# A change to a kernel

A Trainium2 kernel in raw Bass. Each change is traced through the code before it is run; then its result is given, and at the end why.

## The inputs

From the reference program:

~~~python
kernel_name = 'mk_early_fusion_d1_tok_img256_r4_99dbb0'
~~~

The reference program's inputs, by name, type and shape:

~~~text
x: float32 [128, 128, 64, 3]
txt: float32 [128, 77, 64]
L0_tok_ln0_g: float32 [192]
L0_tok_ln0_b: float32 [192]
L0_tok_ln1_g: float32 [128]
L0_tok_ln1_b: float32 [128]
L0_tok_conv1_w: float32 [128, 128, 5, 3]
L0_tok_conv1_b: float32 [128]
L0_tok_conv2_w: float32 [128, 128, 5, 2]
L0_tok_conv2_b: float32 [128]
L0_tok_conv3_w: float32 [256, 128, 5, 2]
L0_tok_conv3_b: float32 [256]
L0_tok_out_w: float32 [128, 64]
L0_tok_out_b: float32 [64]
L0_attn_Wq: float32 [64, 64]
L0_attn_bq: float32 [64]
L0_attn_Wk: float32 [64, 64]
L0_attn_bk: float32 [64]
L0_attn_Wv: float32 [64, 64]
L0_attn_bv: float32 [64]
L0_attn_Wg: float32 [64, 192]
L0_attn_bg: float32 [192]
L0_attn_input_bias: float32 [64]
L0_attn_norm_scale: float32 [64]
L0_ffn_gate_w: float32 [64, 16]
L0_ffn_gate_b: float32 [16]
L0_ffn_w1: float32 [16, 64, 128]
L0_ffn_b1: float32 [16, 128]
L0_ffn_w2: float32 [16, 128, 64]
L0_ffn_b2: float32 [16, 64]
L0_ffn_gamma: float32 [64]
L0_ffn_beta: float32 [64]
~~~

## The kernel

This version passes the check below. Parts that the changes do not touch are left out, as marked.

~~~python
import concourse.bass as bass
from concourse import mybir
from contextlib import ExitStack
F32 = mybir.dt.float32
F16 = mybir.dt.float16
I32 = mybir.dt.int32
U32 = mybir.dt.uint32
ALU = mybir.AluOpType
ACT = mybir.ActivationFunctionType
AX = mybir.AxisListType
class Chain:
    def __init__(self, eng, sem):
        self.eng, self.sem, self.n = eng, sem, 0
# ... lines 14 to 32 left out
def plan(sizes, NG):
# ... lines 34 to 50 left out
    while chunk_close < len(chunks):
        assert t < 60
        for point in POINTS:
            if point[0] == "m":
                here = t * PLACES + int(point[1:])
                for _ in range(2 if NG <= t < NG + 3 and here % PLACES in (6, 8, 9) else 1):
                    x = next_q if next_q < NQ and open_from.get(seg_of_slot[next_q].no, 1 << 30) <= here else None
                    if x is None and hid_q is None and out_q is None:
# ... lines 59 to 63 left out
                    if out_q is not None:
                        out_place[out_q] = here
                    out_q, hid_q = hid_q, x
                    if x is not None:
# ... lines 68 to 75 left out
            else:
# ... lines 77 to 92 left out
                def gather():
                    nonlocal room, chunk_gather
                    while room > 1 and chunk_gather < len(chunks):
                        c = chunk_gather
                        s, lo, hi = chunks[c]
                        last = out_place.get(s.slot0 + s.slots - 1)
                        at = hi - gather_left[c]
                        if last is None or last > t * PLACES + (0, 6, 10, 11)[gap]:
# ... lines 101 to 103 left out
                        if any(closed_at.get(z, (99, 0)) > (t, gap) for z in buffer if z < c and buffer[z] == buffer[c]):
# ... lines 105 to 119 left out
    step_of = {x: k for k, (_, x, _) in enumerate(steps) if x is not None}
    moved, act_weights, results, which, used_by, before = {}, {}, {}, [], {}, []
    late_slot = next((s.slot0 for s in segs if s.routed >= LATE), NQ)
    for q in range(NQ):
# ... lines 124 to 126 left out
        before.append(used_by.get(r))
        used_by[r] = q
        def after(k, earliest):
            return max((step_place[k], k) if k is not None else (0, -1), (earliest, -1))
        load = after(step_of.get(q - 2), opened - 1)
        if q < late_slot:
            weight = after(step_of.get(q - 1), opened - 2)
        else:
            weight = after(None, routed * PLACES + (6 if routed < NG + 3 else 0) + q - seg_of_slot[q].slot0)
            if before[q] is not None:
# ... lines 137 to 144 left out
        else:
            moved.setdefault(step_place.get(k + 1, out_place[q] + 1), []).append((k + 1, 1, q))
# ... lines 147 to 149 left out
    places = (at_place, moved, act_weights, results)
    return segs, chunks, seg_of_slot, steps, places, moves, (closes, finishes), (which, before, shared), buffer, open_from, t
WRING, MORE = 4, 8
SIZES = (1,) * 16
PATTERNS = 12 + len(set(SIZES))
def build(nc, a, out):
# ... lines 156 to 160 left out
    S = T + T2
# ... lines 162 to 165 left out
    with ExitStack() as ctx:
        def sb(name, shape, dt=F32):
            return ctx.enter_context(nc.sbuf_tensor(name, shape, dt))
        def sem(name):
            return ctx.enter_context(nc.semaphore(name))
# ... lines 171 to 216 left out
        for n, place in (("h", "wv"), ("sq", "lf"), ("sq_b", "li"), ("rs", "nq"), ("pos", "nq"), ("cum", "nq"),
                         ("den", "vT"), ("rs_b", "vT"), ("o_log", "xn"), ("u1", "xn2")):
            A[n] = A[place]
# ... lines 220 to 242 left out
        E, F, D_ = 16, 128, 64
        QR = 4 * 128
        SEGS, CHUNKS, SEG_OF, STEPS, AT, MOVES, (CLOSE, FINISH), (WHICH, BEFORE, SHARED), BUFFER, OPEN_FROM, TURNS = plan(SIZES, NG)
        STEPS_AT, MOVED_AT, ACT_WEIGHTS_AT, RESULTS_AT = AT
# ... lines 247 to 251 left out
        XRING, ORING = 3, 4
# ... lines 253 to 258 left out
        before = sb("before", [128, 128])
# ... lines 260 to 273 left out
        experts = [sb(f"expert{k}", [128, 4, 257])[:, :, :] for k in range(WRING)]
        for room in (*full, x_room):
            experts.append(room[:, 0:4 * 257].rearrange("p (n f) -> p n f", n=4))
        for room in (act1, act2, act3):
            experts.append(room[:, :, :, :, :].rearrange("p h w b j -> p (h w b j)").bitcast(F32)[:, 0:4 * 257].rearrange("p (n f) -> p n f", n=4))
        for room in (w_hi[3], w_lo[3]):
            experts.append(room[:, :].bitcast(F32)[:, 0:4 * 257].rearrange("p (n f) -> p n f", n=4))
        xT = sb("xT", [128, 256])
        hid = [sb(f"hid{k}", [128, 4, 128]) for k in range(2)]
        o_tiles = [sb(f"o_tile{k}", [128, 4, D_]) for k in range(ORING)]
# ... lines 284 to 293 left out
        out_rows = out.rearrange("b t f -> (b t) f")
        def halves2(name):
            return flat(name).rearrange("p (c n) -> p c n", c=2)
        weights_loaded = [None] + [sem(f"weights_loaded{k}") for k in (1, 2, 3, 4)]
        gains_loaded = sem("gains_loaded")
        biases_loaded = sem("biases_loaded")
        x_loaded = sem("x_loaded")
        patterns_made = sem("patterns_made")
        conv_weights_hi_made = sem("conv_weights_hi_made")
        conv_weights_lo_made = sem("conv_weights_lo_made")
        dve_step_done = sem("dve_step_done")
        act_step_done = sem("act_step_done")
        variance_ready = [sem(f"var_ready{k}") for k in range(4)]
        inv_dev_ready = [sem(f"rstd_ready{k}") for k in range(4)]
        out_variance_ready = sem("out_variance_ready")
        out_inv_dev_ready = sem("out_inv_dev_ready")
        shift_ready = [sem(f"shift_ready{k}") for k in range(4)]
        shifted = [sem(f"shifted{k}") for k in range(4)]
        norm_ready = [sem(f"full_ready{k}") for k in range(4)]
        norm_hi_ready = [sem(f"hi_ready{k}") for k in range(4)]
        norm_lo_ready = [sem(f"lo_ready{k}") for k in range(4)]
        conv_done = [None] + [sem(f"conv_done{k}") for k in (1, 2, 3)]
        relu_done = [None] + [sem(f"relu_done{k}") for k in (1, 2, 3)]
        result_turned = sem("result_turned")
        turned_result_copied = sem("turned_result_copied")
        token_product_done = sem("token_product_done")
        tokens_ready = sem("tokens_ready")
        rows_zeroed = sem("rows_zeroed")
        logits_loaded = sem("logits_loaded")
        counts_made = sem("counts_made")
        offsets_made = sem("offsets_made")
        offsets_read = sem("offsets_read")
        gate_difference_made = sem("gate_difference_made")
        gate_exp_made = sem("gate_exp_made")
        slots_made = sem("slots_made")
        tile_experts_made = sem("tile_experts_made")
        rows_loaded = [sem(f"rows_loaded{k}") for k in range(2)]
        rows_scattered = [sem(f"rows_scattered{k}") for k in range(2)]
        x_tile_loaded = [sem(f"x_tile_loaded{k}") for k in range(XRING)]
        expert_loaded = [sem(f"expert_loaded{k}") for k in range(WRING + MORE)]
        x_tile_turned = sem("x_tile_turned")
        turned_tile_copied = sem("turned_tile_copied")
# ... lines 336 to 342 stand in the diff
        chunk_added = sem("chunk_added")
        stream_loaded = sem("stream_loaded")
        chunk_done = sem("chunk_done")
        chunk_stored = sem("chunk_stored")
        text_loaded = sem("text_loaded")
        attn_weights_loaded = sem("attn_weights_loaded")
        attn_columns_loaded = sem("attn_columns_loaded")
        attn_weights_zeroed = sem("attn_weights_zeroed")
        attn_constants_made = sem("attn_constants_made")
        filled = {n: sem("filled_" + n) for n in ("cx1", "var1", "f", "i", "k", "v", "q", "o", "sc", "den", "vt", "hacc",
                                                  "ms", "cx3", "var3", "tm", "lg")}
        (squares1_ready, inv_dev1_ready, xn_ready, forget_log_made, log_forget_ready, input_exp_made,
         log_input_ready, keys_ready, values_ready, queries_ready, output_gate_ready, running_max_ready,
         forget_arg_made, forget_scale_ready, input_arg_made, input_scale_ready, weight_arg_made, weight_ready,
         block_decay_arg_made, block_decay_ready, weighted_values_ready, n_times_q_ready, masked_scores_ready, turned_values_copied,
         log_denominator_ready, exponent_steps_made, factor_ready, attention_out_ready, out_squares_ready,
         inv_rms_ready, new_stream_ready, squares3_ready, inv_dev3_ready, xn2_ready, logits_ready,
         tokens_saved) = (sem(n) for n in (
            "squares1_ready", "inv_dev1_ready", "xn_ready", "forget_log_made", "log_forget_ready", "input_exp_made",
            "log_input_ready", "keys_ready", "values_ready", "queries_ready", "output_gate_ready", "running_max_ready",
            "forget_arg_made", "forget_scale_ready", "input_arg_made", "input_scale_ready", "weight_arg_made", "weight_ready",
            "block_decay_arg_made", "block_decay_ready", "weighted_values_ready", "n_times_q_ready", "masked_scores_ready", "turned_values_copied",
            "log_denominator_ready", "exponent_steps_made", "factor_ready", "attention_out_ready", "out_squares_ready",
            "inv_rms_ready", "new_stream_ready", "squares3_ready", "inv_dev3_ready", "xn2_ready", "logits_ready",
            "tokens_saved",
            ))
        token_rows_copied = sem("token_rows_copied")
        block = ctx.enter_context(nc.Block())
        COLS = (3, 3, 2, 2)
        def source(k, b):
            if k == 0:
                return x_in[:, b, :].rearrange("p (j w) -> p w j", w=3)
            return h_relu[k][:, :, b, :] if k < 3 else h_relu[3][:, b, :, :]
        def full_of(k):
            w = COLS[k]
            f = full[k % 2][:, 0:w * GB * J]
            return f.rearrange("p (w b j) -> p w b j", w=w, b=GB) if k < 3 else f.rearrange("p (b w j) -> p w b j", w=w, b=GB)
        def halves(k, h):
            if k == 3:
                return res[:, h].rearrange("p b (w j) -> p w b j", w=2)
            return (act1, act2, act3)[k][:, h, :, :, 2:2 + J]
        def columns(t, k):
            return t.rearrange("p (w j) -> p w j", w=COLS[k])
        def whole(k):
            if k == 0:
                return x_in.rearrange("p b (j w) -> p w b j", w=3)
            return h_relu[k][:, :, :, :] if k < 3 else h_relu[3][:, :, :, :].rearrange("p b w j -> p w b j")
        def gains(k, table):
            w = COLS[k]
            return table[k][:, :].rearrange("p (w j) -> p w j", w=w).unsqueeze(2).to_broadcast([128, w, GB, J])
        SEQ = (("c10", 0, relu_done[1], 3, 1), ("m0",), ("turned", 2, turned_result_copied, 1, 1),
               ("hacc0", 3, attention_out_ready, 2, 1), ("m1",), ("hacc1", 3, attention_out_ready, 2, 2), ("m2",),
               ("tok", 2, tokens_ready, 2, 2), ("c11", 0, relu_done[1], 3, 2), ("m3",), ("ms", 3, act_step_done, 0, 0),
               ("cx1", 2, act_step_done, 0, 0), ("m4",), ("ct",), ("c12", 0, relu_done[1], 3, 3), ("var1", 2, act_step_done, 0, 0),
               ("cx3", 3, act_step_done, 0, 0), ("m5",), ("c30", 1, relu_done[3], 2, 1), ("var3", 3, act_step_done, 0, 0), ("m6",),
               ("f", 2, act_step_done, 0, 0), ("i", 2, act_step_done, 0, 0), ("k", 2, keys_ready, 1, 1),
               ("m7",), ("c31", 1, relu_done[3], 2, 2),
               ("tm0", 3, token_rows_copied, 2, 1), ("tm1", 3, token_rows_copied, 2, 2), ("lg", 3, logits_ready, 1, 1), ("m8",),
               ("v", 2, values_ready, 1, 1), ("q", 2, queries_ready, 1, 1), ("o", 2, act_step_done, 0, 0), ("c20", 0, relu_done[2], 2, 1), ("m9",),
               ("sc0", 2, masked_scores_ready, 4, 1), ("sc1", 2, masked_scores_ready, 4, 2), ("m10",), ("ct_last",),
               ("sc2", 2, masked_scores_ready, 4, 3), ("sc3", 2, masked_scores_ready, 4, 4),
               ("c21", 0, relu_done[2], 2, 2), ("den", 2, act_step_done, 0, 0), ("m11",), ("vt", 2, turned_values_copied, 1, 1))
        PLACE, FREED, READ_AT, free_when = {}, {}, {}, {}
        ring_at = {"conv": 0, "double": 0}
        def place(name, g, sem_, count):
            kind, ring = ("conv", conv_bank) if name[0] == "c" and name[1] in "123" else ("double", double)
            tile = ring[ring_at[kind] % len(ring)]
            if sem_ is act_step_done:
                count = (name, g)
            key = (kind, ring_at[kind] % len(ring))
            ring_at[kind] += 1
            PLACE[name, g], FREED[name, g] = tile, free_when.get(key)
            free_when[key] = (sem_, count)
        def routed_at(t, last):
            return [s for s in SEGS if (s.routed == t + 1 == NG + 3 if last else s.routed == t < NG + 3)]
        for t in range(TURNS):
            for name, *about in SEQ:
                if name[0] == "m" and name != "ms":
# ... lines 421 to 427 stand in the diff
                            place("step", k, turned_tile_copied, x_ + 1)
                elif name in ("ct", "ct_last"):
                    for s in routed_at(t, name == "ct_last"):
                        place("ct", s.no, offsets_read, s.no + 1)
                else:
                    lag, sem_, per, nth = about
                    if 0 <= t - lag < NG:
                        place(name, t - lag, sem_, per * (t - lag) + nth)
        taken = iter(list(PLACE))
        def take(pe, name, g):
            assert next(taken) == (name, g), (name, g)
            if FREED[name, g]:
                sem_, count = FREED[name, g]
                pe.wait_ge(sem_, READ_AT[count] if sem_ is act_step_done else count)
            return PLACE[name, g]
        def on(g):
            return 0 <= g < NG
        def wait(eng, s, count):
            if count > 0:
                eng.wait_ge(s, count)
        def places(t, k):
            return PLACES * t + k
        def scattered(s):
            return 32 * sum(z.width for z in SEGS if z.no <= s.no and z.no % 2 == s.no % 2)
        def gathered(c):
            return 32 * sum(CHUNKS[z][2] - CHUNKS[z][1] for z in range(c + 1) if BUFFER[z] == BUFFER[c])
        def pieces(s, lo, hi):
            parts = []
            if min(hi, s.full) > lo:
                parts.append((128, lo, min(hi, s.full)))
            if hi > s.full:
                parts.append((s.rem, s.full, s.full + 1))
            return parts
        def token_rows(dram, s, p, lo, hi):
            if p == 128:
                return dram[s.base:s.base + 128 * s.full].rearrange("(p c) f -> p c f", p=128)[:, lo:hi]
            return dram[s.base + 128 * s.full:s.base + s.tokens].unsqueeze(1)
        def streamed(c):
            return 16 * sum(len(pieces(*z)) for z in CHUNKS[:c + 1])
        def stored(r, q):
            return 16 * len([z for z in range(q + 1) if z % ORING == r])
        def rows_before(s):
            mine = set(range(rows_at[s.no], rows_at[s.no] + s.width))
            return max((z for z in SEGS[:s.no] if mine & set(range(rows_at[z.no], rows_at[z.no] + z.width))), key=lambda z: z.no, default=None)
        def copy_turned(copy, g, n):
            tile = PLACE[f"tm{n}", g][:, :, :].rearrange("p g (k s b f) -> p k s g b f", k=2, s=2, b=2)
# ... lines 474 to 478 left out
        def load_experts(eng, q, tiles):
            s, r = SEG_OF[q], WHICH[q]
            eng.wait_ge(tile_experts_made, s.no + 1)
            if BEFORE[q] is not None:
                eng.wait_ge(expert_result_ready, BEFORE[q] + 1)
            elif r >= WRING:
                eng.wait_ge(result_turned, NG)
            for n in tiles:
                j = 4 * (q - s.slot0) + n
                e = eng.value_load(tile_expert[j:j + 1, s.no % GR:s.no % GR + 1], min_val=0, max_val=E - 1)
                eng.dma_start(experts[r][:, n, :], a["experts"][bass.ds(e * 128, 128)]).then_inc(expert_loaded[r], 16)
# ... lines 490 to 495 left out
        def load_segment(eng, s):
            eng.wait_ge(tokens_saved, 32 * (s.last + 1))
            wait(eng, slots_made, 2 * s.no)
# ... lines 499 to 502 left out
        def _(sp):
            def load_x(i):
                wait(sp, norm_ready[0], i)
                wait(sp, norm_ready[1], i)
# ... lines 507 to 534 left out
            def text(g):
                wait(sp, filled["tm"], 2 * (g - 1))
# ... lines 537 to 548 left out
            def load_tile(q):
# ... lines 550 to 552 left out
                wait(sp, x_tile_turned, q + 1 - XRING)
                sp.dma_start(x_tiles[q % XRING][:, :, :], slot_rows(xs_dram, XR, q)).then_inc(x_tile_loaded[q % XRING], 16)
            def store_result(q):
# ... lines 556 to 558 left out
                sp.wait_ge(expert_result_ready, q + 1)
                sp.dma_start(slot_rows(es_dram, ER, q), o_tiles[q % ORING][:, :, :]).then_inc(expert_result_stored[q % ORING], 16)
# ... lines 561 to 576 left out
            def expert_rows(t, k):
                if k < PLACES - 1:
                    for s in ROWS_AT.get(places(t, k), ()):
                        load_rows(s)
                for kind, q in MOVED_AT.get(places(t, k), ()):
# ... lines 582 to 587 left out
            for t in range(TURNS + 1):
# ... lines 589 to 612 left out
                for s in ROWS_AT.get(places(t, PLACES - 1), ()):
# ... lines 614 to 621 left out
        def _(dve):
# ... lines 623 to 642 left out
            def attention_constants():
# ... lines 644 to 647 left out
                c.link(dve.tensor_tensor(bias_i[:, :], acol[:, 3:4], acol[:, 6:7], ALU.add))
                dve.tensor_scalar(bias_i[:, :], bias_i[:, :], 0.2, None, ALU.mult)
                dve.tensor_scalar(bias_o[:, :], acol[:, 5:6], -1.0, None, ALU.mult).then_inc(attn_constants_made, 1)
            def norm_stats(k, i, in_sem, in_count):
# ... lines 652 to 656 left out
                dve.tensor_tensor(spread[k][:, :, :], even[:, :, 1:3], odd[:, :, 1:3], ALU.add)
                c.link(dve.tensor_tensor(gap[:, :], even[:, :, 1], odd[:, :, 1], ALU.subtract))
                c.link(dve.tensor_tensor(gap2[:, :], gap[:, :], gap[:, :], ALU.mult))
                dve.scalar_tensor_tensor(var4[k][:, :], spread[k][:, :, 1], 4.0 / (64 * COLS[k]), gap2[:, :],
                                         ALU.mult, ALU.add).then_inc(variance_ready[k], 1)
# ... lines 662 to 664 left out
            def norm_gains(k, i, full_free, full_count):
                dve.wait_ge(shifted[k], i + 1)
                wait(dve, full_free, full_count)
                c.link(dve.tensor_tensor(full_of(k), whole(k), gains(k, gam), ALU.mult))
                dve.tensor_tensor(full_of(k), full_of(k), gains(k, bet), ALU.add).then_inc(norm_ready[k], 1)
# ... lines 670 to 672 left out
            def gates(g):
# ... lines 674 to 676 left out
                dve.tensor_scalar(A["li"], A["li"], -20.0, 10.0, ALU.mult, ALU.add).then_inc(log_input_ready, 1)
            def scans(g):
                dve.wait_ge(log_forget_ready, g + 1)
                dve.wait_ge(log_input_ready, g + 1)
                for p in range(GP):
                    last = dve.tensor_tensor_scan(m_ext[:, p, 1:S + 1], A["lf"][:, p, :], A["li"][:, p, :], 0.0, ALU.add, ALU.max)
                last.then_inc(running_max_ready, 1)
            def spread_exponents(g):
                for p in range(GP):
                    last = dve.tensor_tensor_scan(A["cum"][:, p, :], not_start[:, :], A["lf"][:, p, :], 0.0, ALU.mult, ALU.add)
# ... lines 687 to 697 left out
                for n in range(2):
                    end = BLOCKS[n][1] - 1
                    last = dve.tensor_tensor(decay_arg[:, :, n:n + 1], A["cum"][:, :, end:end + 1], mid[:, :, n + 1:n + 2], ALU.add)
                last.then_inc(block_decay_arg_made, 1)
                c.link(dve.tensor_tensor(A["lf"], A["lf"], m_ext[:, :, 0:S], ALU.add))
                dve.tensor_tensor(A["lf"], A["lf"], m_ext[:, :, 1:S + 1], ALU.subtract).then_inc(forget_arg_made, 1)
                dve.tensor_tensor(A["li"], A["li"], m_ext[:, :, 1:S + 1], ALU.subtract).then_inc(input_arg_made, 1)
                wait(dve, factor_ready, g)
# ... lines 706 to 712 left out
            def normalizer(g):
# ... lines 714 to 718 left out
                c.link(dve.tensor_tensor_scan(flat("nq"), flat("lf"), flat("li"), 0.0, ALU.mult, ALU.add))
                dve.wait_ge(queries_ready, g + 1)
                dve.tensor_tensor(A["nq"], A["nq"], A["qT"], ALU.mult).then_inc(n_times_q_ready, 1)
            def mask(g, n):
                dve.wait_ge(filled["sc"], g * 4 + (n + 1))
                if n == 0:
                    wait(dve, filled["hacc"], g * 2)
                tile = PLACE[f"sc{n}", g]
# ... lines 727 to 736 left out
            def combine(g, n):
                dve.wait_ge(filled["hacc"], g * 2 + (n + 1))
                if n == 0:
                    wait(dve, filled["lg"], g)
                tile, pairs = PLACE[f"hacc{n}", g], slice(2 * n, 2 * n + 2)
# ... lines 742 to 749 left out
                dve.tensor_tensor(u1[:, pairs, 64:128], own12[:, :, 0:64], u1[:, pairs, 64:128], ALU.add)
                c.link(dve.tensor_tensor(u1[:, pairs, 128:S], u1[:, pairs, 128:S], u2[:, pairs, :], ALU.add))
                c.link(dve.tensor_tensor(u1[:, pairs, 128:S], own12[:, :, 141:218], u1[:, pairs, 128:S], ALU.add))
# ... lines 753 to 756 left out
            def residual(g):
# ... lines 758 to 760 left out
                dve.scalar_tensor_tensor(tok, A["h"], acol[:, 7:8], tok, ALU.mult, ALU.add).then_inc(new_stream_ready, 1)
# ... lines 762 to 769 left out
            def choose(s):
# ... lines 771 to 775 left out
                c.link(dve.tensor_tensor(logit, logit, gate_bias[:, :].unsqueeze(1).to_broadcast([128, w, E]), ALU.add))
                for k in range(2):
# ... lines 778 to 782 left out
                    if k == 0:
                        c.link(dve.scalar_tensor_tensor(logit, chosen[0], -1e30, logit, ALU.mult, ALU.add))
                dve.tensor_tensor(gate[:, s.no % GR, 0:w, 1], tops[1], tops[0], ALU.subtract).then_inc(gate_difference_made, 1)
                c.link(dve.tensor_tensor(et[3], chosen[0].rearrange("p t e -> p e t"), chosen[1].rearrange("p t e -> p e t"), ALU.add))
                c.link(dve.tensor_scalar(et[3][:, :, s.full], et[3][:, :, s.full], valid[s.rem][:, 0:1], None, ALU.mult))
                if s.width == WMAX:
                    c.link(dve.tensor_tensor_scan(wide[0][:, 0:w * E], rank_mask[:, :, :].rearrange("p e t -> p (e t)"), wide[3][:, 0:w * E],
                                                  0.0, ALU.mult, ALU.add))
                else:
                    for e in range(E):
                        last = dve.tensor_tensor_scan(et[0][:, e, :], all_ones[:, 0:w], et[3][:, e, :], 0.0, ALU.mult, ALU.add)
                    c.link(last)
                dve.tensor_copy(counts[:, :], et[0][:, :, w - 1]).then_inc(counts_made, 1)
            def take_offsets(s):
                dve.wait_ge(offsets_made, s.no + 1)
                totals = PLACE["ct", s.no]
                dve.tensor_copy(off[:, :], totals[:, 0, 0:E])
                dve.tensor_scalar(tiles_i[:, :], totals[:, 0, E:2 * E], 127.0, None, ALU.add).then_inc(offsets_read, 1)
            def assign(s):
                w, te, et = shapes(s)
                rank, chosen, work = et[0], te[1:3], te[3]
                ring = s.no % GR
                dve.wait_ge(offsets_read, s.no + 1)
                c.link(dve.tensor_scalar(tiles_i[:, :], tiles_i[:, :], 7, None, ALU.logical_shift_right))
                c.link(dve.tensor_copy(tiles_e[:, :], tiles_i[:, :]))
                c.link(dve.tensor_tensor_scan(ends[:, :], all_ones[:, 0:E], tiles_e[:, :], 0.0, ALU.mult, ALU.add))
                c.link(dve.tensor_tensor(tiles_e[:, :], ends[:, :], tiles_e[:, :], ALU.subtract))
                c.link(dve.scalar_tensor_tensor(off[:, :], tiles_e[:, :], 128.0, off[:, :], ALU.mult, ALU.add))
                c.link(dve.tensor_scalar(off[:, :], off[:, :], -1.0, None, ALU.add))
                c.link(dve.tensor_tensor(rank, rank, off[:, :].unsqueeze(2).to_broadcast([128, E, w]), ALU.add))
                for k in range(2):
                    c.link(dve.tensor_tensor(work, chosen[k], rank.rearrange("p e t -> p t e"), ALU.mult))
                    c.link(dve.tensor_reduce(row[:, 0:w], work, AX.X, ALU.add))
                    c.link(dve.tensor_copy(row_i[:, 0:w], row[:, 0:w]))
                    dve.tensor_scalar(high_i[:, 0:w], row_i[:, 0:w], 9, 9, ALU.logical_shift_right, ALU.logical_shift_left)
                    dve.tensor_scalar(tile_i[:, 0:w], row_i[:, 0:w], 7, 3, ALU.logical_shift_right, ALU.bitwise_and)
                    c.link(dve.tensor_scalar(row_i[:, 0:w], row_i[:, 0:w], 127, 2, ALU.bitwise_and, ALU.logical_shift_left))
                    c.link(dve.tensor_tensor(row_i[:, 0:w], row_i[:, 0:w], tile_i[:, 0:w], ALU.bitwise_or))
                    dve.tensor_tensor(slot[:, ring, k, 0:w], row_i[:, 0:w].bitcast(U32), high_i[:, 0:w].bitcast(U32), ALU.bitwise_or).then_inc(slots_made, 1)
                c.link(dve.tensor_scalar(past[:, :], ends[:, :], partition[:, 0:1], None, ALU.is_le))
                c.link(dve.tensor_reduce(tile_e[:, :], past[:, :], AX.X, ALU.add))
                dve.tensor_scalar(tile_expert[:, ring:ring + 1], tile_e[:, :], float(E - 1), None, ALU.min).then_inc(tile_experts_made, 1)
                dve.wait_ge(gate_exp_made, s.no + 1)
                g0, g1 = gate[:, ring, 0:w, 0], gate[:, ring, 0:w, 1]
                c.link(dve.tensor_scalar(g0, g1, 1.0, None, ALU.add))
                c.link(dve.reciprocal(g0, g0))
# ... lines 829 to 838 stand in the diff
                g, y, square, m = got[BUFFER[c_]][:, 0:n], stream[:, 0:n, 0:D_], y_square[:, 0:n], y_mean[:, 0:n]
                dve.wait_ge(chunk_gathered[BUFFER[c_]], gathered(c_))
                c.link(dve.tensor_tensor(g, g, gate[:, s.no % GR, lo:hi, :].unsqueeze(3).to_broadcast([128, n, 2, D_]), ALU.mult))
                dve.wait_ge(stream_loaded, streamed(c_))
                c.link(dve.tensor_tensor(y, y, g[:, :, 0, :], ALU.add))
                dve.tensor_tensor(y, y, g[:, :, 1, :], ALU.add).then_inc(chunk_added, 1)
                dve.wait_ge(chunk_added, c_ + 1)
                c.link(dve.tensor_reduce(m, y, AX.X, ALU.add))
                c.link(dve.tensor_scalar(m, m, 1.0 / D_, None, ALU.mult))
                c.link(dve.tensor_tensor(y, y, m.unsqueeze(2).to_broadcast([128, n, D_]), ALU.subtract))
                c.link(dve.tensor_tensor(square, y, y, ALU.mult))
                dve.tensor_reduce(y_var[:, 0:n], square, AX.X, ALU.add).then_inc(out_variance_ready, 1)
            def close_last(c_):
                s, lo, hi = CHUNKS[c_]
                n = hi - lo
                y = stream[:, 0:n, 0:D_]
                dve.wait_ge(out_inv_dev_ready, c_ + 1)
                c.link(dve.tensor_tensor(y, y, y_rstd[:, 0:n].unsqueeze(2).to_broadcast([128, n, D_]), ALU.mult))
                c.link(dve.tensor_tensor(y, y, ff_gb[:, 0, :].unsqueeze(1).to_broadcast([128, n, D_]), ALU.mult))
                c.link(dve.tensor_tensor(y, y, ff_gb[:, 1, :].unsqueeze(1).to_broadcast([128, n, D_]), ALU.add))
                dve.tensor_tensor(y, y, stream[:, 0:n, D_:2 * D_], ALU.add).then_inc(chunk_done, 1)
            low_weights(1)
            norm_stats(0, 0, x_loaded, 16)
            norm_shift(0, 0)
            norm_gains(0, 0, None, 0)
            for k in (2, 3, 4):
                low_weights(k)
            attention_constants()
            for t in range(TURNS):
                if on(t - 1):
                    norm_stats(2, t - 1, relu_done[2], 2 * t)
                if on(t - 3):
                    exponent(t - 3)
                if on(t - 1):
                    norm_shift(2, t - 1)
                if on(t - 3):
                    combine(t - 3, 0)
                bias_results(t, 0)
                if on(t - 1):
                    norm_gains(2, t - 1, norm_lo_ready[0], t + 1 if on(t) else NG)
                if on(t - 3):
                    combine(t - 3, 1)
                bias_results(t, 1)
                bias_results(t, 2)
                for s in routed_at(t, False):
                    choose(s)
                if (t, 0) in CLOSE:
                    close_first(CLOSE[t, 0])
                if (t, 0) in FINISH:
                    close_last(FINISH[t, 0])
                if on(t - 3):
                    residual(t - 3)
                bias_results(t, 3)
                for s in routed_at(t, False):
                    take_offsets(s)
                    assign(s)
                if on(t):
                    norm_stats(1, t, relu_done[1], 3 * t + 3)
                bias_results(t, 4)
                if on(t - 2):
                    normed(t - 2)
                if on(t):
                    norm_shift(1, t)
                bias_results(t, 5)
                if on(t):
                    norm_gains(1, t, norm_lo_ready[3], t - 1)
                if on(t - 3):
                    normed2(t - 3)
                bias_results(t, 6)
                if (t, 1) in CLOSE and on(t):
                    close_first(CLOSE[t, 1])
                if on(t - 2):
                    gates(t - 2)
                if on(t + 1):
                    norm_stats(0, t + 1, x_loaded, 16 * t + 32)
                if on(t - 2):
                    scans(t - 2)
                if on(t + 1):
                    norm_shift(0, t + 1)
                bias_results(t, 7)
                if on(t - 2):
                    spread_exponents(t - 2)
                bias_results(t, 8)
                for s in routed_at(t, True):
                    choose(s)
                if on(t + 1):
                    norm_gains(0, t + 1, norm_lo_ready[2], t)
                if on(t - 1):
                    norm_stats(3, t - 1, relu_done[3], 2 * t)
                bias_results(t, 9)
                if on(t - 2):
                    for n in range(2):
                        mask(t - 2, n)
                if on(t - 1):
                    norm_shift(3, t - 1)
                if on(t - 2):
                    normalizer(t - 2)
                bias_results(t, 10)
                for s in routed_at(t, True):
                    take_offsets(s)
                    assign(s)
                if on(t - 2):
                    mask(t - 2, 2)
                    mask(t - 2, 3)
                    weigh(t - 2)
                if on(t - 1):
                    norm_gains(3, t - 1, norm_lo_ready[1], t + 1 if on(t) else NG)
                bias_results(t, 11)
                if (t, 1) in CLOSE and not on(t):
                    close_first(CLOSE[t, 1])
                if (t, 1) in FINISH:
                    close_last(FINISH[t, 1])
        @block.scalar
        def _(act):
            c = Chain(act, act_step_done)
            act.preload_act_table_set("natural_log_exp_and_others")
            def high_weights(k):
                act.wait_ge(weights_loaded[k], 16)
                act.activation(w_hi[k][:, :], w_raw[k], ACT.Copy, scale=WS).then_inc(conv_weights_hi_made, 1)
            def root(k, i):
                act.wait_ge(variance_ready[k], i + 1)
                c.link(act.activation(lnv[:, k, :], var4[k][:, :], ACT.Ln, bias=eps[:, 0:1], scale=0.25))
                act.activation(rstd[k][:, :], lnv[:, k, :], ACT.Exp, scale=-0.5).then_inc(inv_dev_ready[k], 1)
            def close_root(c_):
                s, lo, hi = CHUNKS[c_]
                r, v = y_rstd[:, 0:hi - lo], y_var[:, 0:hi - lo]
# ... lines 965 to 972 left out
            def high(k, i, free, count):
                act.wait_ge(norm_ready[k], i + 1)
                wait(act, free, count)
                for b in range(COLS[k]):
                    last = act.activation(halves(k, 0)[:, b], full_of(k)[:, b], ACT.Copy)
                last.then_inc(norm_hi_ready[k], 1)
            def relu(k, i, w):
                n = COLS[k]
                act.wait_ge(conv_done[k], i * n + (w + 1))
                if w == 0:
                    wait(act, norm_ready[k], i)
# ... lines 984 to 986 left out
                src = PLACE[f"c{k}{w}", i][:, :].rearrange("p (b j) -> p b j", b=GB)
                bias = (0, 0, 1, 2 + w)[k]
                act.activation(dst, src, ACT.Relu, bias=cb[:, bias:bias + 1], scale=UNSCALE).then_inc(relu_done[k], 1)
            def turned(i):
                act.wait_ge(result_turned, i + 1)
                wait(act, token_product_done, i)
                wait(act, filled["sc"], i * 4)
                wait(act, n_times_q_ready, i)
                act.activation(resT.rearrange("p h b t -> p h (b t)"), PLACE["turned", i][:, :, :].bitcast(F16), ACT.Copy).then_inc(turned_result_copied, 1)
            def tokens(i):
                act.wait_ge(token_product_done, i + 1)
                wait(act, filled["tm"], 2 * (i - 1))
                for h in range(2):
                    q = slice(64 * h, 64 * h + 64)
                    act.activation(A[tokens_of(i)][q, :, 0:T], PLACE["tok", i][q, 0, :].rearrange("p (b t) -> p b t", b=GP),
                                   ACT.Identity, bias=cb[q, 4:5], scale=UNSCALE).then_inc(tokens_ready, 1)
            def bank2(name, g):
                return PLACE[name, g][:, :, 0:HALF]
# ... lines 1005 to 1007 left out
            def centred_square(g, name, dst, sq, sem_out):
                act.wait_ge(filled[name], g + 1)
                read(name, g, act.activation(halves2(dst), bank2(name, g), ACT.Copy))
                act.activation(A[sq], A[dst], ACT.Square).then_inc(sem_out, 1)
            def centred1(g):
                wait(act, exponent_steps_made, 2 * g)
                wait(act, n_times_q_ready, g)
                centred_square(g, "cx1", "xn", "sq", squares1_ready)
            def centred3(g):
                wait(act, filled["lg"], g)
# ... lines 1018 to 1037 left out
            def project(g, name, dst, bias, scale, sem_out, free, count):
                act.wait_ge(filled[name], g + 1)
                wait(act, free, count)
                act.activation(halves2(dst), bank2(name, g), ACT.Identity, bias=bias, scale=scale).then_inc(sem_out, 1)
            def output_gate(g):
                act.wait_ge(filled["o"], g + 1)
                read("o", g, act.activation(halves2("o_log"), bank2("o", g), ACT.Exp, bias=bias_o[:, 0:1], scale=-1.0))
                act.activation(A["o_log"], A["o_log"], ACT.Ln, bias=one[:, 0:1]).then_inc(output_gate_ready, 1)
            def exp_in_place(name, argument_made, count, exp_made, scale=1.0):
                act.wait_ge(argument_made, count)
                act.activation(A[name], A[name], ACT.Exp, scale=scale).then_inc(exp_made, 1)
            def decays(g):
                act.wait_ge(block_decay_arg_made, g + 1)
                wait(act, attention_out_ready, g * 2)
                act.activation(decay[:, :, 0:2], decay_arg[:, :, :], ACT.Exp).then_inc(block_decay_ready, 1)
            def values(g):
                act.wait_ge(filled["vt"], g + 1)
                wait(act, filled["hacc"], g * 2)
                tile = PLACE["vt", g][:, :, :].rearrange("p c (g s) -> p c g s", g=2)
                act.activation(vt[:, :, 0:128].rearrange("p (c g) s -> p c g s", g=2), tile[:, :, :, 0:128], ACT.Copy)
                act.activation(vt[0:T2, :, 128:256].rearrange("p (c g) s -> p c g s", g=2), tile[0:T2, :, :, 128:256],
                               ACT.Copy).then_inc(turned_values_copied, 1)
            def log_den(g):
                act.wait_ge(filled["den"], g + 1)
                act.wait_ge(weighted_values_ready, g + 1)
                read("den", g, act.activation(halves2("den"), bank2("den", g), ACT.Abs))
                act.activation(A["den"], A["den"], ACT.Ln, bias=tiny[:, 0:1]).then_inc(log_denominator_ready, 1)
            def turned_copy(g):
                wait(act, tokens_saved, g * 32)
                for n in range(2):
                    act.wait_ge(filled["tm"], g * 2 + (n + 1))
                    copy_turned(lambda o, i: act.activation(o, i, ACT.Copy), g, n).then_inc(token_rows_copied, 1)
                act.wait_ge(filled["lg"], g + 1)
                tile = PLACE["lg", g][:, 0, 0:256].rearrange("p (s b e) -> p s b e", s=2, b=GB)
                for s_, (dst, rows_) in enumerate(((tm0, 128), (tm1, T2))):
                    last = act.activation(dst[0:rows_, :, 128:144], tile[0:rows_, s_], ACT.Copy)
                last.then_inc(logits_ready, 1)
            def gate_exp(s):
                g1 = gate[:, s.no % GR, 0:s.width, 1]
                act.wait_ge(gate_difference_made, s.no + 1)
                act.activation(g1, g1, ACT.Exp).then_inc(gate_exp_made, 1)
            def evict(t, k):
                for step in STEPS_AT.get(places(t, k), ()):
                    hidden, turned_, result = STEPS[step]
                    tile = PLACE["step", step]
                    if hidden is not None:
# ... lines 1084 to 1091 stand in the diff
                        wait(act, expert_product_done, hidden - 1)
                        for n in range(4):
# ... lines 1094 to 1102 stand in the diff
            root(0, 0)
            scale_rows(0, 0)
            high(0, 0, conv_done[1], 0)
            for k in (2, 3, 4):
                high_weights(k)
            act.wait_ge(biases_loaded, 16 * 5)
            act.wait_ge(attn_constants_made, 1)
            for t in range(TURNS):
                if on(t - 1):
                    root(2, t - 1)
                if on(t):
                    relu(1, t, 0)
                evict(t, 0)
                if on(t - 3):
                    exp_in_place("gexp", exponent_steps_made, (t - 3) * 2 + 2, factor_ready, scale=-1.0)
                if on(t - 2):
                    turned(t - 2)
                if on(t - 1):
                    scale_rows(2, t - 1)
                evict(t, 1)
                evict(t, 2)
                if on(t - 1):
                    high(2, t - 1, conv_done[3], (t - 1) * 2)
                if t == 2:
                    act.wait_ge(rows_zeroed, 16 * XR)
                if on(t - 2):
                    tokens(t - 2)
                if on(t - 3):
                    square_h(t - 3)
                if on(t):
                    relu(1, t, 1)
                evict(t, 3)
                if on(t - 3):
                    inverse_root(t - 3, "ms", "rs_b", inv_rms_ready, eps8)
                if on(t - 2):
                    centred1(t - 2)
                evict(t, 4)
                if (t, 0) in CLOSE:
                    close_root(CLOSE[t, 0])
                for s in routed_at(t, False):
                    gate_exp(s)
                if on(t):
                    relu(1, t, 2)
                    root(1, t)
                if on(t - 2):
                    wait(act, filled["den"], t - 2)
# ... lines 1149 to 1215 left out
        def _(pool):
# ... lines 1217 to 1224 left out
            def low(k, i, free, count):
                pool.wait_ge(norm_hi_ready[k], i + 1)
                wait(pool, free, count)
# ... lines 1228 to 1280 left out
            def gather(c, lo, hi):
                s, first, _ = CHUNKS[c]
                if lo == 0:
                    last = s.slot0 + s.slots - 1
                    for r in range(ORING):
                        pool.wait_ge(expert_result_stored[r], stored(r, last))
                z = max((z for z in range(c) if BUFFER[z] == BUFFER[c]), default=None)
                if lo == first and z is not None:
# ... lines 1289 to 1296 left out
            def move_rows(t, gap_):
                for what, number, lo, hi in MOVES.get((t, gap_), ()):
# ... lines 1299 to 1316 left out
        def _(pe):
# ... lines 1318 to 1353 left out
            def product(g, name, weights, src):
# ... lines 1355 to 1413 left out
            def expert_steps(t, k):
                for step in STEPS_AT.get(places(t, k), ()):
                    hidden, turned_, result = STEPS[step]
                    tile = take(pe, "step", step)
                    if hidden is not None:
                        wt = experts[WHICH[hidden]]
                        pe.wait_ge(turned_tile_copied, hidden + 1)
                        r = WHICH[hidden]
                        pe.wait_ge(expert_loaded[r], 64 * WHICH[:hidden + 1].count(r))
# ... lines 1423 to 1426 left out
                    if turned_ is not None:
                        pe.wait_ge(x_tile_loaded[turned_ % XRING], 16 * (turned_ // XRING + 1))
                        for n in range(2):
                            mm = pe.transpose(tile[:, 1, 256 + 128 * n:384 + 128 * n],
                                              x_tiles[turned_ % XRING][:, 2 * n:2 * n + 2, :].rearrange("p n f -> p (n f)"), ident32[:, :])
                        mm.then_inc(x_tile_turned, 1)
                    if result is not None:
                        pe.wait_ge(hidden_ready, result + 1)
                        for n in range(4):
                            mm = pe.matmul(tile[:, 0, 256 + 64 * n:320 + 64 * n], hid[result % 2][:, n, :],
                                           experts[WHICH[result]][:, n, 128:192], start=True, stop=True)
                        mm.then_inc(expert_product_done, 1)
            for t in range(TURNS):
# ... lines 1440 to 1460 left out
                if on(t - 3):
                    pe.wait_ge(out_squares_ready, t - 2)
                    product(t - 3, "ms", average, "sq_b")
                if on(t - 2):
                    pe.wait_ge(tokens_ready, (t - 2) * 2 + 2)
                    pe.wait_ge(text_loaded, (t - 2) * 16 + 16)
                    product(t - 2, "cx1", centre, tokens_of(t - 2))
# ... lines 1468 to 1472 left out
                if on(t - 2):
                    pe.wait_ge(squares1_ready, t - 1)
                    product(t - 2, "var1", average, "sq")
                if on(t - 3):
                    pe.wait_ge(new_stream_ready, t - 2)
                    product(t - 3, "cx3", centre, tokens_of(t - 3))
# ... lines 1479 to 1481 left out
                if on(t - 3):
                    pe.wait_ge(squares3_ready, t - 2)
                    product(t - 3, "var3", average, "sq_b")
                expert_steps(t, 6)
                if on(t - 2):
                    pe.wait_ge(xn_ready, t - 1)
                    for name in PROJ[0:3]:
                        product(t - 2, name, w_proj[name], "xn")
# ... lines 1490 to 1498 left out
                if on(t - 2):
                    for name in PROJ[3:6]:
                        product(t - 2, name, w_proj[name], "xn")
# ... lines 1502 to 1515 left out
                if on(t - 2):
                    pe.wait_ge(n_times_q_ready, t - 1)
                    product(t - 2, "den", total, "nq")
# ... lines 1519 to 1521 left out
def kernel(**kw):
# ... lines 1523 to 1532 left out
    arr = {
# ... lines 1534 to 1544 left out
        "experts": c(np.concatenate([np.tile(ff["w1"], (1, 2, 1)), ff["w2"], np.repeat(ff["b2"][:, None, :], 128, axis=1),
# ... lines 1546 to 1553 left out
~~~

## The check

Each version is built for the chip and then run in the instruction-level simulator with its race detector on. The run must end, and the outputs must be finite and agree with the reference within bounds. A version can fail by a data race, a semaphore race, a deadlock, NaN or inf, wrong values, a read of memory that it has not written, or a refusal by the build. The simulator fills memory that was never written with NaN and refuses most reads of bytes that still belong to an earlier tile.

## Change 1, to the kernel above

~~~diff
--- before.py
+++ after.py
@@ -336,7 +336,6 @@
         hidden_product_done = sem("hidden_product_done")
         hidden_ready = sem("hidden_ready")
         expert_product_done = sem("expert_product_done")
-        expert_result_copied = sem("expert_result_copied")
         expert_result_ready = sem("expert_result_ready")
         expert_result_stored = [sem(f"expert_result_stored{k}") for k in range(ORING)]
         chunk_gathered = [sem(f"chunk_gathered{k}") for k in range(2)]
@@ -421,7 +420,7 @@
                     for k in STEPS_AT.get(PLACES * t + int(name[1:]), ()):
                         h_, x_, o_ = STEPS[k]
                         if o_ is not None:
-                            place("step", k, expert_result_copied, o_ + 1)
+                            place("step", k, expert_result_ready, o_ + 1)
                         elif h_ is not None:
                             place("step", k, hidden_ready, h_ + 1)
                         else:
@@ -829,10 +828,18 @@
                 c.link(dve.tensor_tensor(g1, g1, g0, ALU.mult))
                 c.link(dve.tensor_scalar(gate[:, ring, s.full, :], gate[:, ring, s.full, :], valid[s.rem][:, 0:1], None, ALU.mult))
             def bias_results(t, k):
-                for q in RESULTS_AT.get(places(t, k), ()):
-                    dve.wait_ge(expert_result_copied, q + 1)
-                    o = o_tiles[q % ORING]
-                    dve.tensor_tensor(o[:, :, :], o[:, :, :], experts[WHICH[q]][:, :, 192:256], ALU.add).then_inc(expert_result_ready, 1)
+                for step in STEPS_AT.get(places(t, k), ()):
+                    hidden, turned_, q = STEPS[step]
+                    if q is None:
+                        continue
+                    if turned_ is not None:
+                        dve.wait_ge(turned_tile_copied, turned_ + 1)
+                    if hidden is not None:
+                        dve.wait_ge(hidden_ready, hidden + 1)
+                    dve.wait_ge(expert_product_done, q + 1)
+                    wait(dve, expert_result_stored[q % ORING], stored(q % ORING, q - ORING) if q >= ORING else 0)
+                    product = PLACE["step", step][:, 0, 256:512].rearrange("p (n f) -> p n f", n=4)
+                    dve.tensor_tensor(o_tiles[q % ORING][:, :, :], product, experts[WHICH[q]][:, :, 192:256], ALU.add).then_inc(expert_result_ready, 1)
             def close_first(c_):
                 s, lo, hi = CHUNKS[c_]
                 n = hi - lo
@@ -1084,8 +1091,6 @@
                         act.wait_ge(hidden_product_done, hidden + 1)
                     if turned_ is not None:
                         act.wait_ge(x_tile_turned, turned_ + 1)
-                    if result is not None:
-                        act.wait_ge(expert_product_done, result + 1)
                     if turned_ is not None:
                         act.activation(xT[:, :], tile[:, 1, 256:512], ACT.Copy).then_inc(turned_tile_copied, 1)
                     if hidden is not None:
@@ -1094,9 +1099,6 @@
                             last = act.activation(hid[hidden % 2][:, n, :], tile[:, n % 2, 128 * (n // 2):128 * (n // 2) + 128], ACT.Relu,
                                                   bias=experts[WHICH[hidden]][:, n, 256:257])
                         last.then_inc(hidden_ready, 1)
-                    if result is not None:
-                        wait(act, expert_result_stored[result % ORING], stored(result % ORING, result - ORING) if result >= ORING else 0)
-                        act.activation(o_tiles[result % ORING][:, :, :].rearrange("p n f -> p (n f)"), tile[:, 0, 256:512], ACT.Copy).then_inc(expert_result_copied, 1)
                 for q in ACT_WEIGHTS_AT.get(places(t, k), ()):
                     load_experts(act, q, range(2, 4))
             high_weights(1)
~~~

### Trace

1. The hunks, in order.
   - Semaphore `expert_result_copied` is removed.
   - `place("step", k, ...)` for a step with a result now frees its PSUM tile on `expert_result_ready` at `o_ + 1`.
   - `bias_results` on VectorE walks `STEPS_AT` instead of `RESULTS_AT`. It waits `turned_tile_copied`, `hidden_ready`, `expert_product_done` and `expert_result_stored`, then adds `PLACE["step", step][:, 0, 256:512]` to the expert's columns 192:256, into `o_tiles`.
   - `evict` on ScalarE loses its early wait on `expert_product_done` for `result + 1`.
   - `evict` also loses the copy of the result to `o_tiles`, with its wait on `expert_result_stored`.

2. The layout of a step tile is fixed by the printed lines. It has two banks of 512 fp32 per partition.
   - The hidden product is read at `tile[:, n % 2, 128 * (n // 2):128 * (n // 2) + 128]`. So n=0 and n=2 are bank 0, columns 0:128 and 128:256, and n=1 and n=3 are bank 1.
   - The transposes go to bank 1, columns 256:512.
   - The result goes to `tile[:, 0, 256 + 64 * n:320 + 64 * n]`, which is bank 0, columns 256:512.

   The hidden product and the result therefore share bank 0 on all 128 partitions.

3. Removed name: are there remaining users of `expert_result_copied`? The printed ones are the declaration, `place`, `bias_results` and the copy, and all four are gone. The left-out lines cannot be searched. Among the printed lines the name is closed.

4. Operands of the new VectorE add: one input is PSUM fp32 [128, 4, 64]. The other is SBUF `experts[...][:, :, 192:256]`, also [128, 4, 64], and the output is SBUF. The 256 columns rearrange to 4 by 64, so the shapes agree. At most one tensor input is PSUM, which is the limit the Trainium skill's PSUM page gives. The b2 columns were read by the old add too, and PE waits `expert_loaded[r]` for the same tile before its hidden product, which precedes `expert_product_done`.

5. The `o_tiles` ring: does the add overwrite a tile still being stored? For q=0..3 the count is 0, and `wait` skips it. For q=4 it is `stored(0, 0)` = 16, so the store of q=0 has landed. For q=9 it is `stored(1, 5)` = 32, covering 1 and 5. The wait that left ScalarE reappears on the new writer. The stores wait `expert_result_ready` at `q + 1`, and the add raises it once per result, in order if the steps are in order. Closed.

6. Slot release: could PE retake the tile while ScalarE still reads it? The add waits `hidden_ready, hidden + 1` and `turned_tile_copied, turned_ + 1` whenever the step has those parts. `expert_result_ready` then implies that ScalarE is done with the tile. VectorE also cannot read bank 0 while ScalarE reads it. Those two waits separate that pair of engines.

7. The third pair is PE against ScalarE. PE issues a step in this order: hidden matmuls, two transposes with `mm.then_inc(x_tile_turned, 1)`, then `pe.wait_ge(hidden_ready, result + 1)` and four result matmuls ending in `mm.then_inc(expert_product_done, 1)`.

   The plan's `out_q, hid_q = hid_q, x` makes hidden the previous x and result the previous hidden. The regular middle step is therefore (hidden=q, turned=q+1, result=q-1). For hidden=5 this is (5, 6, 4).

   PE's result wait is `hidden_ready` >= 5, raised when ScalarE finished hidden 4 in the step before. It does not wait for hidden 5 to be read. So the result matmuls of step (5, 6, 4) may run as soon as the transposes are issued.

8. What holds ScalarE back now? For (5, 6, 4) it waits `hidden_product_done` >= 6 and `x_tile_turned` >= 7, copies bank 1, then reaches `wait(act, expert_product_done, hidden - 1)`, which is 4. Result 4 raises the count to 5, so a count of 4 only proves that result 3 is done. That wait protects `hid[5 % 2]`, last read for result 3. It falls one short of ordering the present result.

   ScalarE then reads bank 0, columns 0:128 (n=0) and 128:256 (n=2). Meanwhile PE may be writing bank 0, columns 256:512. Before the change, `act.wait_ge(expert_product_done, result + 1)` = 5 stood ahead of every read of the tile and ordered exactly this.

9. Does anything else order the pair? PE completing matmuls in order helps only if ScalarE waits on the last one, and the two earlier increments precede the result matmuls. In the other direction, PE would have to wait `hidden_ready` >= 6 before result 4, and it waits for 5. The left-out lines 1423 to 1426 lie inside the hidden product, before the transposes, so they cannot put ScalarE behind the later result. The columns are disjoint, so no bytes overlap. The Trainium skill's PSUM page says the collision is by bank and 32-partition quadrant, with disjoint columns of one bank included, and that a reader then mostly gets wrong data.

10. Edge steps: the first step (None, 0, None) and the second (0, 1, None) have no result and cannot collide. The third, (1, 2, 0), is the first with the conflict. ScalarE needs `expert_product_done` >= 0 there, which is skipped, while PE writes result 0. A step with hidden and result but no turned tile has no bank 1 copy in between, so the overlap is closer still. The final step (None, None, last) has no ScalarE read.

11. Deadlock from the longer slot hold: in SEQ, "m0" takes a double tile, then "turned", then "hacc0". VectorE runs `combine(t - 3, 0)`, which needs hacc0 filled, before `bias_results(t, 0)`, which now frees m0. With three double tiles hacc0 does not need m0's slot. With two it would, and the engines would wait on each other for ever. The ring's length is in left-out lines, so this stays a lesser possibility.

12. Weighing: the new VectorE access is guarded against ScalarE, PE and the stores. The removed ScalarE wait leaves a read and a write of bank 0 unordered from the first step that has both a hidden product and a result, and in every regular step after it. That follows from the printed waits. The hang depends on an unseen ring length. The forecast is a race reported as a PSUM bank conflict between PE's result matmuls and ScalarE's hidden reads.

Verdict before the run: it fails with a data race (chance of passing: 8 in 100).

### Result

The version failed with a data race.

~~~text
PsumBankConflict: PSUM bank conflict (core 0): Activation READ(double1) and the earlier PE WRITE(double1) both use PSUM bank 4, partitions 0-31, and nothing orders them: the earlier instruction is PE instruction #1455 and engine Activation is only synchronized with PE instructions through #1451.
Prior Instruction I-27706 :  PE Matmult out=[dt.float32@double1_set+448:[[1024, 128], [1, 64]]] in=[dt.float32@expert0_set+899:[[1028, 128], [1, 64]], dt.float32@hid0_set+384:[[512, 128], [1, 128]]] start_tensor_calc=True stop_tensor_calc=True tile_size=(128, 128) tile_position=(0, 0)  update:S[expert_product_done]++1
Current Instruction I-18699 : ACT Activation out=[dt.float32@hid1_set:[[512, 128], [1, 128]]] in=[dt.float32@double1_set:[[1024, 128], [1, 128]], dt.float32@expert1_set+256:[[1028, 128], [1, 1]], 1, 0] func=ActivationFunctionType.Relu 
~~~

## Trying a fix

Steps 8 and 10 found it. PE #1455 is result 0's n=3 matmul; #1451 is the last transpose. ScalarE's `hid1` Relu reads `double1`, bank 4, in step (1, 2, 0). The removed `act.wait_ge(expert_product_done, result + 1)` must stand before ScalarE's tile reads.

~~~diff
--- before.py
+++ after.py
@@ -1092,4 +1092,6 @@
                     if turned_ is not None:
                         act.wait_ge(x_tile_turned, turned_ + 1)
+                    if result is not None:
+                        act.wait_ge(expert_product_done, result + 1)
                     if turned_ is not None:
                         act.activation(xT[:, :], tile[:, 1, 256:512], ACT.Copy).then_inc(turned_tile_copied, 1)
~~~

ScalarE again reads a step tile only after PE's last matmul into it, while VectorE keeps the result add and its waits on ScalarE. No PE wait in a step depends on ScalarE reading that same step, so this wait closes no cycle. The remaining risk is the longer slot hold until VectorE's add; bank 4 for `double1` makes a ring of three double tiles likely, and in that order the printed sequence shows no cycle. Chance of passing: 85 in 100.

The patched version deadlocked.

~~~text
DeadlockException: Deadlock detected!
simulate(): machine quiescent with 42 timeline(s) still parked — deadlock:
  core 0 I-13211: parked on SemWait { wait: SyncWait { sync_type: semaphore, id: 116, ant_name: Some("rstd_ready0"), wait_mode: sem_ge_imm, wait_value: Some(7), wait_reg: None }, receive_overhead_ns: 7 }
  core 0 I-13214: parked on DeviceAcquire { device: Engine { engine: DVE, component: WAIT_STAGE }, role: OTHER, parts: DeviceParts { mask: 65535, mode: 0 } }
  core 0 I-18841: parked on SemWait { wait: SyncWait { sync_type: semaphore, id: 217, ant_name: Some("filled_lg"), wait_mode: sem_ge_imm, wait_value: Some(3), wait_reg: None }, receive_overhead_ns: 8 }
  core 0 I-18842: parked on DeviceAcquire { device: Engine { engine: Activation, component: WAIT_STAGE }, role: OTHER, parts: DeviceParts { mask: 65535, mode: 0 } }
[cut]
~~~

### A second try, on top of the first

The collision is gone, and a deadlock that it hid now shows. VectorE waits for `rstd_ready0` 7, `norm_shift(0, 6)` in turn 5. ScalarE waits for `filled_lg` 3, `turned_copy(2)`, which likely precedes `root(0, 6)`. With three double tiles, likely, m7, tm0, tm1, lg gives lg the tile of m7. Change 1 frees that in `bias_results(5, 7)`, behind `norm_shift(0, 6)`: a cycle. ScalarE's former copy freed it earlier. The add must precede that shift. The same slip threatens m3: by ms, cx1, m4 its tile goes to m4, ScalarE runs `close_root` after `evict(t, 4)`, and `bias_results(t, 3)` follows `close_last`. If one chunk is in `CLOSE[t, 0]` and `FINISH[t, 0]`, that is a cycle too, so that add moves as well.

~~~diff
--- before.py
+++ after.py
@@ -888,4 +888,5 @@
                 bias_results(t, 1)
                 bias_results(t, 2)
+                bias_results(t, 3)
                 for s in routed_at(t, False):
                     choose(s)
@@ -896,5 +897,4 @@
                 if on(t - 3):
                     residual(t - 3)
-                bias_results(t, 3)
                 for s in routed_at(t, False):
                     take_offsets(s)
@@ -921,7 +921,7 @@
                 if on(t - 2):
                     scans(t - 2)
+                bias_results(t, 7)
                 if on(t + 1):
                     norm_shift(0, t + 1)
-                bias_results(t, 7)
                 if on(t - 2):
                     spread_exponents(t - 2)
~~~

The add for m7 needs only PE's step and ScalarE's eviction, which the version before the change already needed before lg could be filled. So lg fills, ScalarE reaches the root and VectorE's shift proceeds. The order of the adds is kept, so counts do not change. Places 8 to 11 rest on ScalarE's left-out order, where another such cycle may show, and the earlier m3 add might meet a store that waits for `close_last`. A pass is likelier than not. Chance of passing: 62 in 100.

The patched version passed the check.

The run confirms the restored wait and the reordering together; a chip was not tried. The patch cures both faults and keeps the add on VectorE. The first try's "must stand before ScalarE's tile reads" is too strong: the `xT` copy reads bank 1, so it needs no wait on the result matmuls, which write bank 0. The printed sequence shows only a part of the cycle that the run met: the ring's length and ScalarE's order of `turned_copy` and `root(0, t + 1)` are in left-out lines, so the account of the m7 cycle takes them from the messages. The second try's "needs only PE's step and ScalarE's eviction" leaves out one wait: the add also waits for `expert_result_stored` of result q - 4, as the old copy did. The m3 move guesses at left-out lines and is unproven alone.

## Why change 1 failed

Two rules decide the case. The Trainium skill's PSUM page says that two engines on one bank and quadrant collide even at disjoint columns, and that the reads then mostly return wrong data. Before the change, `act.wait_ge(expert_product_done, result + 1)` in `evict` kept ScalarE's reads behind PE's result product. A chip would raise the collision whenever the two accesses overlap in time; that is not run.

The second rule concerns the slot. A PSUM tile is free only when a signal shows its last read complete, so that signal must not stand in its engine's program order behind a wait that itself needs the next user of the tile. Before the change ScalarE's copy in `evict` gave the tile back. The change gave that signal to VectorE, in `bias_results(t, 7)` behind `norm_shift(0, t + 1)`. The run with only the wait restored hung, and the patched version, with the place 7 add moved ahead of the shift and the place 3 add moved too, ran to the end.

The trace in hindsight. The forecast of a data race was right. Steps 7 and 8 decided it, and step 10 named the step in the message, (1, 2, 0).

Step 3 could not search the left-out lines. Step 11 saw the right kind of danger, a longer slot hold that closes a cycle, but tested it only at m0 and hacc0, and step 12 weighed no other hang. The patched version still has `combine(t - 3, 0)` ahead of `bias_results(t, 0)` and runs to the end, so that hang does not occur there. The hang came at place 7, and the bank conflict hid it in the first run. The same question had to be asked of every place: which tile in `SEQ` takes the slot next, and what VectorE waits for before its add.

To carry over. When a PSUM evacuation moves to another engine, check whether the wait removed with it also kept the old engine's remaining reads of that bank apart from the matmuls, even at disjoint columns. Then check, at each place, that nothing ahead of the new evacuation in its engine's order waits for work that needs the freed slot.
